# A change to a kernel

A Trainium2 kernel in raw Bass. Each change is traced through the code before it is run; then its result is given, and at the end why.

## The inputs

From the reference program:

~~~python
kernel_name = 'mk_vit_tower_d2_tok_img768_r4_ec25e6'
~~~

The reference program's inputs, by name, type and shape:

~~~text
x: float32 [16, 3, 96, 96]
L0_tok_ln1_g: float32 [768]
L0_tok_ln1_b: float32 [768]
L0_tok_W: float32 [768, 192]
L0_tok_b: float32 [192]
L0_tok_ln2_g: float32 [192]
L0_tok_ln2_b: float32 [192]
L0_tok_cls_token: float32 [192]
L0_tok_pos_embed: float32 [1, 37, 192]
L0_attn_log_slope: float32 [12]
L0_attn_Wq: float32 [192, 192]
L0_attn_Wk: float32 [192, 192]
L0_attn_Wv: float32 [192, 192]
L0_attn_Wo: float32 [192, 192]
L0_attn_Wg1: float32 [192, 16]
L0_attn_Wg2: float32 [16, 192]
L0_attn_ln_w: float32 [192]
L0_attn_ln_b: float32 [192]
L0_ffn_norm1_w: float32 [192]
L0_ffn_w_qkv: float32 [192, 1152]
L0_ffn_w_out: float32 [768, 192]
L0_ffn_norm2_w: float32 [192]
L0_ffn_w_router: float32 [192, 16]
L0_ffn_w_gate_up: float32 [16, 192, 768]
L0_ffn_w_down: float32 [16, 384, 192]
L1_attn_w_qkv: float32 [576, 192]
L1_attn_g_qkv: float32 [192]
L1_attn_w_proj: float32 [192, 192]
L1_attn_g_proj: float32 [192]
L1_ffn_gate_weight: float32 [8, 192]
L1_ffn_gate_bias: float32 [8]
L1_ffn_w1: float32 [8, 128, 192]
L1_ffn_w2: float32 [8, 192, 128]
L1_ffn_w3: float32 [8, 128, 192]
L1_ffn_sw1: float32 [128, 192]
L1_ffn_sw2: float32 [192, 128]
L1_ffn_sw3: float32 [128, 192]
~~~

## The kernel

This version passes the check below. Parts that the changes do not touch are left out, as marked.

~~~python
from contextlib import ExitStack
import numpy as np
import concourse.bass as bass
from concourse import mybir
ALU = mybir.AluOpType
ACT = mybir.ActivationFunctionType
AX = mybir.AxisListType
F32 = mybir.dt.float32
BF16 = mybir.dt.bfloat16
U32 = mybir.dt.uint32
IMAGES = 16
PATCHES = 36
SEQ = PATCHES + 1
PER_TILE = 3
ROWS = PER_TILE * SEQ
TILES = -(-IMAGES // PER_TILE)
GROUP = 3
GROUPS = TILES // GROUP
COLS = GROUP * ROWS
TOKENS = IMAGES * SEQ
PITCH = 112
PADDED = TILES * PITCH
E = 192
KH = E // 2
PD = 768
PCH = PD // 128
HEADS = 12
HD1 = E // HEADS
HD2 = 64
KV = 3
REP = HEADS // KV
EXPERTS0, FF0 = 16, 384
EXPERTS1, FF1 = 8, 128
# ... lines 34 to 36 left out
BLOCK = 128
ASSIGNED = 2 * TOKENS
BLOCKS = (ASSIGNED + EXPERTS0 * (BLOCK - 1)) // BLOCK
# ... lines 40 to 42 left out
STAGES = {"first": range(EXPERTS0 + 3), "late": range(EXPERTS0 + 3, BLOCKS)}
# ... lines 44 to 48 left out
CONST_AT = {}
# ... lines 50 to 63 left out
def live_cols(g):
    return min(COLS, TOKENS - g * COLS)
# ... lines 66 to 72 left out
def vit_tower(nc, consts, patches, w_patch, ln1_gb, rows_e, pos_rows, cls_rows, slopes, wqk1, wv1, wo1, wg1, wg2,
              norm_cols, wqk2, wv2, wout2, wrouter0, w_gate_up, w_down, w_tern, g_tern, w_gate1, gate_bias,
              w13, w2, out):
    with ExitStack() as ctx:
        S = Semaphores(nc, ctx)
# ... lines 78 to 107 stand in the diff
        ident = const("ident")
        decay = sb("decay", [ROWS, 4, 3, ROWS])
        ident_bf = sb("ident_bf", [128, 128], BF16)
# ... lines 111 to 114 left out
        tern = sb("tern", [KH, 2, 6 * E], BF16)
# ... lines 116 to 119 left out
        area_a = sb("area_a", [128, TILES * PD])
        area_b = sb("area_b", [128, PCH * TILES * ROWS])
        area_c = sb("area_c", [128, 8 * TILES * ROWS])
        area_d = sb("area_d", [128, 12 * COLS])
        def part(area, at, rows, pattern, **sizes):
            n = 1
            for size in sizes.values():
                n *= size
# ... lines 128 to 134 stand in the diff
        mv = sb("mean_var", [ROWS, NORMS, TILES, 2])
        ve = sb("var_eps", [ROWS, NORMS, TILES])
        vt = sb("var_tmp", [ROWS, NORMS, TILES])
        rstd = sb("rstd", [ROWS, NORMS, TILES])
        y0 = sb("y0", [ROWS, TILES, E])
        z0 = sb("z0", [ROWS, TILES, E])
# ... lines 141 to 147 stand in the diff
        g1_t = part(area_d, TILES * E + HD1, KH, "n", n=TILES * ROWS)
        gate1, o1_c = (part(area_a, n * 3 * TILES * ROWS, 128, "m n", m=3, n=TILES * ROWS) for n in range(2))
        o_rows = sb("o_rows", [ROWS, TILES, E])
        PB = 3
        area_e = sb("area_e", [128, 2 * PB * HEADS * ROWS])
        p_buf = part(area_e, 0, ROWS, "s p n", s=PB, p=HEADS, n=ROWS)
        pt_buf = part(area_e, PB * HEADS * ROWS, ROWS, "s p n", s=PB, p=HEADS, n=ROWS)
        wp_sb = part(area_e, 0, 128, "c n", c=PCH, n=E)
# ... lines 156 to 163 stand in the diff
        v2 = sb("v2", [ROWS, TILES, KV, HD2])
        nmax = sb("nmax", [ROWS, TILES, HEADS])
        rsum = sb("rsum", [ROWS, TILES, HEADS])
        o2_t = patch_t
        hh = z0
        m_t = x_t
# ... lines 170 to 184 left out
        over_f = sb("over_f", [1, OVERFLOW, EXPERTS0])
        over_n = sb("over_n", [1, OVERFLOW])
        over_u = sb("over_u", [1, OVERFLOW], U32)
        used_u = sb("used_u", [1, 1], U32)
        pair_w = sb("pair_w", [ROWS, 2, TILES])
# ... lines 190 to 200 stand in the diff
        xr = xr_all[0:ROWS]
        at_position = area_d[0:ROWS, 0:TILES * BLOCK].bitcast(BF16).rearrange("p (k n) -> p k n", k=2 * TILES)
        in_block = part(area_d, TILES * BLOCK, ROWS, "k n", k=2 * TILES, n=BLOCKS)
        block_id = area_d[0:ROWS, TILES * BLOCK + 2 * TILES * BLOCKS:TILES * BLOCK + 4 * TILES * BLOCKS].bitcast(
            BF16).rearrange("p (k a n) -> p k a n", k=2 * TILES, a=2)
        silu_buf = part(area_c, 0, 128, "s n", s=2, n=TOKENS)
# ... lines 207 to 210 left out
        q_int_t = area_d[0:KH, 4 * COLS:6 * COLS].bitcast(BF16).rearrange("p (c n) -> p c n", c=2)
# ... lines 212 to 216 left out
        v3 = part(area_d, 6 * COLS, ROWS, "t h n", t=TILES, h=HEADS, n=HD1 + 1)
# ... lines 218 to 222 left out
        def by_tile(slot, width=E, rows=ROWS):
            return slot[:].rearrange("p b (s x) -> p (b s) x", s=2)[0:rows, 0:GROUP, 0:width]
        def tile_cols(t):
            return slice(t * ROWS, (t + 1) * ROWS)
        def group_tiles(g):
            return range(g * GROUP, (g + 1) * GROUP)
        def gt(g):
            return slice(g * GROUP, (g + 1) * GROUP)
        def gcols(g, n=COLS):
            return slice(g * COLS, g * COLS + n)
# ... lines 233 to 236 left out
        slot_of = {}
        ring = {"uses": 0, "freed": [[] for _ in range(RING)]}
        def take(pe, key, *freed_by):
            n = ring["uses"] % RING
            for s, value in ring["freed"][n]:
                pe.wait_ge(S[s], value)
            ring["freed"][n] = list(freed_by)
            ring["uses"] += 1
            slot_of[key] = psum[n]
            return psum[n]
# ... lines 247 to 250 left out
        def whole_tiles(g):
            at = g * COLS
            return out[at:at + WHOLE[g] * ROWS, :].rearrange("(t p) n -> p t n", p=ROWS)
        def late_needed(engine):
            used = engine.value_load(used_u[0:1, 0:1], min_val=0, max_val=OVERFLOW)
            return used > len(STAGES["first"]) - EXPERTS0
        block = ctx.enter_context(nc.Block())
        @block.tensor
        def _(pe):
# ... lines 260 to 277 stand in the diff
                for u in range(PCH // 2):
                    freed = ([("patch_t_dve", u + 1), ("patch_t_act", u + 1)] if g == 0
                             else [("patch_t_act", PCH // 2 + 2 * (u + 1))])
                    slot = take(pe, ("patch_t", g, u), *freed)
# ... lines 282 to 291 left out
                for i, t in enumerate(group_tiles(g)):
                    for c in range(PCH):
                        last = mm(by_tile(slot)[:, i, :], patch_t[:, c, tile_cols(t)], wp_sb[:, c, :],
                                  start=(c == 0), stop=(c == PCH - 1))
                last.then_inc(S["embed_done"], 1)
            pe.wait_ge(S["w_attn1_loaded"], 80)
            pe.wait_ge(S["consts_loaded"], 16)
            for g in range(GROUPS):
# ... lines 300 to 316 stand in the diff
                    slot = take(pe, ("gate1", g, u), ("gate1_tanh", 2 * g + u + 1))
                    for b, m in enumerate(parts):
                        last = mm(slot[:, b, 0:COLS], wg2_sb[:, m, :], g1_t[:, gcols(g)], start=True, stop=True)
# ... lines 320 to 329 left out
            def decay_values(t):
                slot = take(pe, ("decay_out", t), ("o1_gated", t + 1))
                pe.wait_ge(S["energy_decayed"], 2 * t + 2)
                for m in range(3):
                    for j in range(4):
                        at = t * E + (4 * m + j) * HD1
# ... lines 336 to 355 left out
            decay_values(TILES - 1)
            pe.wait_ge(S["w_attn2_loaded"], 64)
# ... lines 358 to 368 stand in the diff
                slot = take(pe, ("swap", g, u), ("qk2_sin", n + 1))
                for b in range(2):
                    last = mm(slot[:, b, 0:COLS], const("swap"), raw[:, n % 2, b, :], start=True, stop=True)
# ... lines 372 to 410 left out
            def attend2(t):
# ... lines 412 to 414 left out
                for b, at, heads, kvs in ((0, 0, 4, (0, 1)), (1, 8, 2, (2, 2))):
                    for half, kv in enumerate(kvs):
                        first = at + half * heads
# ... lines 418 to 441 left out
            for g in range(GROUPS):
                pe.wait_ge(S["x_normed"], 4 + g + 1)
                rows_to_columns(xr, g, ("m_t", g), "x_turned", ("m_t_ready", g + 1))
                pe.wait_ge(S["m_t_ready"], g + 1)
# ... lines 446 to 457 stand in the diff
                    pe.wait_ge(S["ff_hidden"], hidden_after)
                    for i, t in enumerate(group_tiles(g)):
                        rows = min(ROWS, TOKENS - t * ROWS)
                        for c in range(pieces):
                            last = mm(by_tile(slot, rows=rows)[:, i, :], hid[:, n % 2, c, t * ROWS:t * ROWS + rows],
# ... lines 463 to 467 left out
            for t in range(TILES):
                rows = min(ROWS, TOKENS - t * ROWS)
# ... lines 470 to 474 left out
            for k in range(2):
                for t in range(TILES):
                    rows = min(ROWS, TOKENS - t * ROWS)
# ... lines 478 to 482 left out
            slot = take(pe, "tern_sum", ("tern_mean_ready", 1))
            mm(slot[:, 0, 0:2], ones[0:KH, :], tern_abs[:], start=True, stop=True).then_inc(S["tern_sum_done"], 1)
            def run_blocks(when):
                blocks = STAGES[when]
                def turn_block(n):
# ... lines 488 to 507 stand in the diff
                    slot = take(pe, (when, "down", n), (f"{when}_out", n + 1))
                    for c in range(3):
                        last = mm(slot[:, 0, 0:E], hid_t[:, n % 2, c, :], wdn_sb[:, n % DOWN_SLOTS, c, :],
# ... lines 511 to 536 left out
            def project_ints(g):
# ... lines 538 to 546 left out
                for m in range(3):
                    slot = take(pe, ("qk3", g, m), ("k3_scaled", 3 * g + m + 1), ("q3_copied", 3 * g + m + 1))
                    for b in range(2):
                        for c in range(2):
                            at = b * 384 + m * 128
# ... lines 552 to 558 stand in the diff
                    slot = take(pe, ("score3", t, jp), ("below_max", 2 * t + jp + 1))
                    for b in range(2):
                        mm(slot[0:ROWS, b, 0:COLS], ident_bf[0:ROWS, 0:ROWS], on_tiles(block_bf[:], 3),
                           start=True, stop=False, skip_group_check=True)
# ... lines 563 to 568 left out
            def attend3(t):
# ... lines 570 to 573 left out
                for m in range(3):
                    for j in range(4):
                        p = 3 * j + m
                        at = (t * HEADS + 4 * m + j) * (HD1 + 1)
# ... lines 578 to 587 left out
            for t in range(TILES):
# ... lines 589 to 592 left out
                pe.wait_ge(S["v3_scaled"], t // GROUP + 1)
# ... lines 594 to 597 left out
                    attend3(t - 2)
                if t >= 3:
# ... lines 600 to 606 stand in the diff
            attend3(TILES - 1)
            turn_back3(TILES - 2)
            turn_back3(TILES - 1)
            turn_ints(0, 2)
# ... lines 611 to 620 stand in the diff
                rows_to_columns(xn, g, ("x4_t", g), "x_turned", ("x_t_ready", 4 + g + 1))
# ... lines 622 to 633 stand in the diff
                if n <= EXPERTS1:
                    feed_up(n, w13(n), x_t)
                feed_down(n - 1, w2_sb[:, order[n - 1]].unsqueeze(1), 1, n)
        @block.sync
        def _(sp):
            def load(dst, src, sem):
                sp.dma_start(dst, src).then_inc(S[sem], 16)
# ... lines 641 to 643 left out
            load(ln1_sb[:], ln1_gb, "ln1_loaded")
            for t in group_tiles(1):
                load(patch_all[:, t, :], patches[t], "patch_loaded1")
            load(wp_sb[:], w_patch.rearrange("(c p) e -> p c e", p=128), "w_patch_loaded")
            load(re_all[:], rows_e, "rows_loaded")
            load(pos_all, pos_rows, "rows_loaded")
# ... lines 650 to 668 stand in the diff
                rows = ys_dram[k * PADDED + tail:(k + 1) * PADDED, :]
                load(rows, patches[TILES - 1, PITCH - rows.shape[0]:, 0:E], "ys_blanked")
                edges = ys_dram[k * PADDED:k * PADDED + tail // PITCH * PITCH, :].rearrange("(t p) n -> t p n", p=PITCH)
                load(edges[:, ROWS, :], patches[0:TILES - 1, ROWS, 0:E], "ys_blanked")
            def expert_of(b):
                return b if b < EXPERTS0 else overflow_expert[b - EXPERTS0]
            def load_up(when, n):
# ... lines 676 to 683 stand in the diff
                        sp.wait_ge(S[f"{when}_down"], n - DOWN_SLOTS + 1)
                    load(wdn_sb[:, n % DOWN_SLOTS], w_down[expert_of(STAGES[when][n])].rearrange("(c p) n -> p c n", p=128),
                         f"{when}_down_loaded{n % DOWN_SLOTS}")
            def first_weights(when):
                for n in range(UP_SLOTS):
                    load_up(when, n)
                    load_down(when, n)
            def stream_blocks(when):
                for n in range(len(STAGES[when])):
                    load_up(when, n + UP_SLOTS)
                    load_down(when, n + UP_SLOTS)
            sp.wait_ge(S["attended"], TILES)
            first_weights("first")
# ... lines 697 to 703 stand in the diff
            stream_blocks("first")
            for n in range(YB):
                sp.wait_ge(S[f"first_stored{n}"], 16 * len(STAGES["first"][n::YB]))
            with sp.If(late):
                first_weights("late")
                stream_blocks("late")
                for n in range(YB):
                    sp.wait_ge(S[f"late_stored{n}"], 16 * len(STAGES["late"][n::YB]))
            sp.wait_ge(S["ys_blanked"], 64)
            for g in range(GROUPS):
                for k in range(2):
# ... lines 715 to 723 stand in the diff
                    sp.dma_start(whole_tiles(g)[p:q], h[3][p:q, g * GROUP:g * GROUP + WHOLE[g], :]).then_inc(S["stored"], 16)
            sp.wait_ge(S["stored"], 16 * (2 * GROUPS + 2))
        @block.gpsimd
        def _(pool):
# ... lines 728 to 751 left out
            nc.gpsimd.tensor_copy(before_bf[:], const("before"))
            nc.gpsimd.tensor_copy(ident_bf[:], ident).then_inc(S["masks_made"], 1)
# ... lines 754 to 782 left out
            def route_blocks(when):
                blocks = STAGES[when]
                def gather(n):
                    if n < len(blocks):
                        if n >= XB:
                            pool.wait_ge(S[f"{when}_turned"], n - XB + 1)
                        nc.gpsimd.indirect_dma_start(
                            xb[:, n % XB, :], None, xs_dram,
                            bass.IndirectOffsetOnAxis(ap=source_u[:, blocks[n]:blocks[n] + 1], axis=0)).then_inc(
                                S[f"{when}_in{n % XB}"], 16)
                for n in range(XB):
                    gather(n)
                for n in range(len(blocks)):
                    gather(n + XB)
                    pool.wait_ge(S[f"{when}_out"], n + 1)
# ... lines 798 to 804 stand in the diff
            with pool.If(late):
                route_blocks("late")
# ... lines 807 to 812 left out
        def _(act):
            fn = nc.scalar.activation
# ... lines 815 to 824 left out
            for hd in range(HEADS):
                last = fn(decay[:, hd % 4, hd // 4, :], const("ahead", ROWS), ACT.Exp, scale=slope_sb[:, hd:hd + 1])
# ... lines 827 to 833 stand in the diff
                    act.wait_ge(S["qk1_done"], 3 * g + m + 1)
                    fn(qk1[:, :, m, gcols(g)], slot_of[("qk1", g, m)][:, :, 0:COLS], ACT.Silu).then_inc(S["qk1_silu"], 1)
                act.wait_ge(S["v1_done"], g + 1)
                fn(v1[:, gt(g), :], by_tile(slot_of[("v1", g)]), ACT.Silu).then_inc(S["v1_silu"], 1)
                act.wait_ge(S["g1_done"], g + 1)
                fn(g1_t[:, gcols(g)], slot_of[("g1", g)][0:KH, 0, 0:COLS], ACT.Copy).then_inc(S["g1_copied"], 1)
                for u, parts in enumerate((slice(0, 2), slice(2, 3))):
                    act.wait_ge(S["gate1_done"], 2 * g + u + 1)
                    fn(gate1[:, parts, gcols(g)], slot_of[("gate1", g, u)][:, 0:2 - u, 0:COLS], ACT.Tanh,
                       scale=0.5).then_inc(S["gate1_tanh"], 1)
            act.wait_ge(S["norm_cols_loaded"], 16)
# ... lines 845 to 851 stand in the diff
                    n = 4 * g + u
                    act.wait_ge(S["qk2_done"], n + 1)
# ... lines 854 to 856 left out
                    fn(raw[:, n % 2], slot_of[("qk2", g, u)][:, :, 0:COLS], ACT.Copy).then_inc(S["qk2_raw"], 1)
                act.wait_ge(S["v2_done"], g + 1)
                src = by_tile(slot_of[("v2", g)])
# ... lines 860 to 862 left out
            def exps(n, unit, heads, src):
# ... lines 864 to 866 left out
                for i in range(heads):
                    at = 8 * unit + i
# ... lines 869 to 871 left out
            def turned_probs(n):
# ... lines 873 to 875 left out
                fn(pt_buf[:, n % PB, 8:12, :], slot_of[("probs_t", n, 1)][0:ROWS, 0, 0:4 * ROWS].rearrange(
                    "p (i x) -> p i x", x=ROWS), ACT.Copy).then_inc(S["probs_t_act"], 1)
# ... lines 878 to 893 left out
            columns2(TILES - 2)
            columns2(TILES - 1)
# ... lines 896 to 902 stand in the diff
            fn(pair_w[:, 1, :], rt[0][:, :, 0], ACT.Exp).then_inc(S["router_exp"], 1)
            def run_blocks(when):
                blocks = STAGES[when]
                def block_columns(n):
                    act.wait_ge(S[f"{when}_turned"], n + 1)
# ... lines 908 to 914 stand in the diff
                for n in range(len(blocks)):
                    if n + 1 < len(blocks):
                        block_columns(n + 1)
                    act.wait_ge(S[f"{when}_up"], 2 * n + 1)
# ... lines 919 to 927 left out
            def silu(n):
                act.wait_ge(S["ff_up"], 2 * n + 1)
                if n >= 2:
                    act.wait_ge(S["ff_hidden"], n - 1)
# ... lines 932 to 934 left out
                last.then_inc(S["ff_silu"], 1)
# ... lines 936 to 942 left out
            def scales_and_queries(g):
                int_columns(g, g)
                act.wait_ge(S["dq_done"], 3 * g + 3)
                fn(dq[:, gcols(g)], slot_of[("dq", g)][:, 0, 0:COLS], ACT.Copy).then_inc(S["dq_ready"], 1)
                for m in range(3):
                    act.wait_ge(S["qk3_done"], 3 * g + m + 1)
                    fn(qk3[:, 0, m, gcols(g)], slot_of[("qk3", g, m)][:, 0, 0:COLS], ACT.Copy).then_inc(S["q3_copied"], 1)
            def columns3(t):
# ... lines 951 to 953 left out
                fn(o3_c[:, t % 2, :], slot_of[("attend3", t)][:, 0, 0:COLS], ACT.Copy).then_inc(S["o3_columns"], 1)
            for g in range(GROUPS):
                scales_and_queries(g)
            for t in range(TILES):
                n = TILES + t
                for jp in range(2):
                    act.wait_ge(S["below_max"], 2 * t + jp + 1)
                    p = p_buf[:, (TILES + n) % PB, 6 * jp:6 * jp + 6, :]
                    fn(p, p, ACT.Exp, scale=q_scale[:, t:t + 1]).then_inc(S["probs"], 1)
# ... lines 963 to 980 left out
            act.wait_ge(S["ff_added"], GROUPS * (EXPERTS1 + 1))
# ... lines 982 to 985 left out
        def _(dve):
# ... lines 987 to 1056 left out
            v.tensor_tensor(flat, flat, on_tiles(keep, HEADS), ALU.mult).then_inc(S["decay_ready"], 1)
# ... lines 1058 to 1125 left out
            def negative_max(n, unit, src, per):
                dve.wait_ge(S["score_done"], 2 * n + unit + 1)
                at = (8 if n < TILES else 6) * unit
                dst = nmax[:, n % TILES, at:at + 2 * per].rearrange("p (b i) -> p b i", b=2)
# ... lines 1130 to 1143 left out
            for t in range(TILES):
                for u, per in enumerate((4, 2)):
                    src = slot_of[("score2", t, u)][0:ROWS, :, 0:per * ROWS].rearrange("p b (i x) -> p b i x", x=ROWS)
                    negative_max(t, u, src, per).then_inc(S["nmax_ready"], 1)
# ... lines 1148 to 1159 left out
            for g in range(GROUPS):
                dve.wait_ge(S["logits0_done"], g + 1)
                v.tensor_copy(lg[:, gt(g), :], by_tile(slot_of[("logits0", g)], EXPERTS0)).then_inc(S["logits0_copied"], 1)
# ... lines 1163 to 1248 left out
            v.tensor_scalar(tern[:], tern_f[:], -1.0, None, ALU.max).then_inc(S["tern_ready"], 1)
            def run_blocks(when):
                blocks = STAGES[when]
                for n in range(len(blocks) + 1):
                    if n < len(blocks):
                        dve.wait_ge(S[f"{when}_up"], 2 * n + 2)
# ... lines 1255 to 1257 left out
                        v.tensor_tensor(hid_t[:, n % 2].rearrange("p c n -> p (c n)"), sb_silu[:, n % 2, :],
                                        slot_of[(when, "up", n)][:, 1, 0:3 * BLOCK], ALU.mult).then_inc(S[f"{when}_hidden"], 1)
                    if n >= 1:
                        dve.wait_ge(S[f"{when}_down"], n)
                        if n > YB:
                            dve.wait_ge(S[f"{when}_stored{(n - 1) % YB}"], 16 * ((n - 1) // YB))
                        v.tensor_copy(yb[:, (n - 1) % YB, :], slot_of[(when, "down", n - 1)][:, 0, 0:E]).then_inc(
# ... lines 1265 to 1268 left out
            with dve.If(late):
                for n in range(YB):
                    dve.wait_ge(S[f"first_stored{n}"], 16 * len(STAGES["first"][n::YB]))
                run_blocks("late")
            dve.wait_ge(S["h2_base"], 2)
            def hidden(n, buffer, piece):
                dve.wait_ge(S["ff_silu"], n + 1)
                dve.wait_ge(S["ff_up"], 2 * n + 2)
# ... lines 1277 to 1280 left out
                last.then_inc(S["ff_hidden"], 1)
            def add_expert(n, dst, weight):
                for g in range(GROUPS):
                    dve.wait_ge(S["ff_down"], GROUPS * n + g + 1)
                    for i, t in enumerate(group_tiles(g)):
                        rows = min(ROWS, TOKENS - t * ROWS)
# ... lines 1287 to 1310 left out
            def h2_rows(g):
                dve.wait_ge(S[f"tokens_back{g}"], 32)
                for k in range(2):
                    for t in group_tiles(g):
                        rows = min(ROWS, TOKENS - t * ROWS)
# ... lines 1316 to 1329 left out
            def keys_and_values3(g):
# ... lines 1331 to 1335 left out
                dve.wait_ge(S["v3_done"], g + 1)
                src = by_tile(slot_of[("v3", g)])
# ... lines 1338 to 1340 left out
                last.then_inc(S["v3_scaled"], 1)
            def below_max3(t):
# ... lines 1343 to 1345 left out
                for jp in range(2):
                    src = slot_of[("score3", t, jp)][0:ROWS, :, 0:COLS].rearrange("p b (i x) -> p b i x", x=ROWS)
# ... lines 1348 to 1352 left out
            def scaled3(t):
                dve.wait_ge(S["o3_turned"], t + 1)
                src = slot_of[("o3_rows", t)][0:ROWS, 0, 0:384].rearrange("p (i d) -> p i d", d=32)
# ... lines 1356 to 1380 left out
            def h3_rows(g):
                dve.wait_ge(S["attn3_done"], g + 1)
                src = by_tile(slot_of[("attn3", g)])
# ... lines 1384 to 1386 left out
                last.then_inc(S["h3_ready"], 1)
                dve.wait_ge(S["h3_ready"], g + 1)
# ... lines 1389 to 1398 left out
            h3_rows(0)
            normalise(LN_H3, 0, xn[:, gt(0), :], h[3][:, gt(0), :]).then_inc(S["x_normed"], 1)
# ... lines 1401 to 1407 stand in the diff
            pairs = rt[0][:, :, 0:8].rearrange("p t (g e) -> p t g e", e=2)
            after(v.memset(rt[1][:], MASKED))
            after(v.tensor_tensor(rt[1][:, :, 0:4], pairs[:, :, :, 0], pairs[:, :, :, 1], ALU.add))
# ... lines 1411 to 1443 left out
def constants():
    c = np.zeros((128, CONST_WIDTH), np.float32)
    def put(name, value):
        at, width = CONST_AT[name]
# ... lines 1448 to 1452 left out
    same = r[:, None] // SEQ == r[None, :] // SEQ
# ... lines 1454 to 1482 left out
def kernel(**inputs):
# ... lines 1484 to 1495 left out
    def on_rows(w):
        return np.broadcast_to(w, (PITCH,) + w.shape)
    def padded_heads(w):
# ... lines 1499 to 1509 stand in the diff
        "w_patch": channels_first(a["L0_tok_W"]),
        "ln1_gb": ln1.reshape(2, PCH, 128).transpose(2, 0, 1),
        "rows_e": on_rows(np.stack([a["L0_tok_b"], a["L0_tok_ln2_g"], a["L0_tok_ln2_b"], a["L0_attn_ln_w"],
                                    a["L0_attn_ln_b"]])),
# ... lines 1514 to 1539 stand in the diff
    for name, value in arrays.items():
        arrays[name] = value = np.ascontiguousarray(value)
        args.append(nc.dram_tensor(name, value.shape, mybir.dt.from_np(value.dtype), kind="ExternalInput").ap())
    out = nc.dram_tensor("out", (TOKENS, E), F32, kind="ExternalOutput").ap()
# ... lines 1544 to 1546 left out
~~~

## The check

Each version is built for the chip and then run in the instruction-level simulator with its race detector on. The run must end, and the outputs must be finite and agree with the reference within bounds. A version can fail by a data race, a semaphore race, a deadlock, NaN or inf, wrong values, a read of memory that it has not written, or a refusal by the build. The simulator fills memory that was never written with NaN and refuses most reads of bytes that still belong to an earlier tile. The race detector takes semaphore waits and drains, with what follows from them, as order. Queue order serves between TensorE's matmuls and transposes, except in the row-tile case below; on another engine it does not order a compute instruction's write after an earlier compute instruction's read, whatever the distance. It also counts as data races, when nothing orders them, two engines on one PSUM bank and 32-partition quadrant, reads included; two matmuls from different row tiles of one tiling mode into one bank and quadrant; and two Pool instructions in which different Q7 cores both read or both write the same 16 partitions, the cores being counted from each operand's start partition. A wait on an engine's compute instruction covers its earlier compute instructions. Most reads of SBUF or PSUM bytes last written under another tensor's name are refused, padding included.

## Change 1, to the kernel above

~~~diff
--- before.py
+++ after.py
@@ -78,30 +78,31 @@
         def sb(name, shape, dt=F32):
             return ctx.enter_context(nc.sbuf_tensor(name, shape, dt))
         c_sb = sb("consts_sb", [128, CONST_WIDTH])
-        xs_dram = nc.dram_tensor("xs_dram", (PADDED, E), F32, kind="Internal").ap()
+        xs_dram = nc.dram_tensor("xs_dram", (PADDED, 256), F32, kind="Internal").ap()
         ys_dram = nc.dram_tensor("ys_dram", (2 * PADDED + SLOTS, E), F32, kind="Internal").ap()
         ln1_sb = sb("ln1_gb_sb", [128, 2, PCH])
         re_all = sb("rows_e_sb", [PITCH, 5, E])
         re_sb = re_all[0:ROWS]
         slope_all = sb("slope_sb", [PITCH, HEADS])
         slope_sb = slope_all[0:ROWS]
-        wqk1_sb = sb("wqk1_sb", [KH, 2, 2, 3, 128])
-        wv1_sb = sb("wv1_sb", [KH, 2, E])
+        wqk1_sb = sb("wqk1_sb", [128, 3, 3, 128])
+        wv1_sb = sb("wv1_sb", [128, 2, E])
         wo1_sb = sb("wo1_sb", [128, 3, E])
-        wg1_sb = sb("wg1_sb", [KH, 2, KH])
+        wg1_sb = sb("wg1_sb", [128, 2, KH])
         wg2_sb = sb("wg2_sb", [KH, 3, 128])
-        ncol_sb = sb("norm_cols_sb", [KH, 2, 2])
-        wqk2_sb = sb("wqk2_sb", [KH, 2, 8, 128])
-        wv2_sb = sb("wv2_sb", [KH, 2, E])
+        ncol_sb = sb("norm_cols_sb", [128, 2, 2])
+        wqk2_sb = sb("wqk2_sb", [128, 4, 3, 128])
+        wv2_sb = sb("wv2_sb", [128, 2, E])
         wout2_sb = sb("wout2_sb", [128, 6, E])
-        wr0_sb = sb("wr0_sb", [KH, 2, EXPERTS0])
+        wr0_sb = sb("wr0_sb", [128, 2, EXPERTS0])
         wt_sb = sb("w_tern_sb", [KH, 2, 5 * E + E])
         gt_all = sb("g_tern_sb", [PITCH, 2, E])
         gt_sb = gt_all[0:ROWS]
-        wr1_sb = sb("wr1_sb", [KH, 2, EXPERTS1])
+        wr1_sb = sb("wr1_sb", [128, 2, EXPERTS1])
         gb_all = sb("gate_bias_sb", [PITCH, EXPERTS1])
         gb_sb = gb_all[0:ROWS]
         UP_SLOTS, DOWN_SLOTS = 3, 4
+        FULL = 2 * FF0
         def const(name, rows=128):
             at, width = CONST_AT[name]
             return c_sb[0:rows, at:at + width]
@@ -128,7 +129,7 @@
             return area[0:rows, at:at + n].rearrange(f"rows ({pattern}) -> rows {pattern}", **sizes)
         patch_all = part(area_a, 0, PITCH, "t n", t=TILES, n=PD)
         patch_x = patch_all[0:ROWS]
-        w13_sb = part(area_a, 0, KH, "c e n", c=2, e=EXPERTS1 + 1, n=2 * FF1)
+        w13_sb = part(area_a, 0, 128, "e s n", e=EXPERTS1 + 1, s=3, n=FF1)
         patch_t = part(area_b, 0, 128, "c n", c=PCH, n=TILES * ROWS)
         w2_sb = part(area_b, 0, FF1, "e n", e=EXPERTS1 + 1, n=E)
         stats = sb("stats", [ROWS, TILES, 2, 6])
@@ -141,7 +142,7 @@
         h = [sb(f"h{n}", [ROWS, TILES, E]) for n in range(3)]
         h.append(h[0])
         xn = sb("xn", [ROWS, TILES, E])
-        x_t = sb("x_t", [KH, 2, TILES * ROWS])
+        x_t = sb("x_t", [128, 2, TILES * ROWS])
         qk1 = part(area_c, 0, 128, "a m n", a=2, m=3, n=TILES * ROWS)
         v1 = part(area_d, 0, ROWS, "t n", t=TILES, n=E)
         v1_wide = area_d[0:ROWS, 0:TILES * E + HD1]
@@ -156,8 +157,8 @@
         pos_all, cls_all = (area_e[0:PITCH, (PCH + n) * E:(PCH + n + 1) * E] for n in range(2))
         pos_sb, cls_sb = pos_all[0:ROWS], cls_all[0:ROWS]
         gm_rows, add_rows = (area_e[0:ROWS, (PCH + n) * E:(PCH + n + 1) * E] for n in (2, 3))
-        wgu_sb = part(area_e, 0, KH, "s c n", s=UP_SLOTS, c=2, n=2 * FF0)
-        wdn_sb = part(area_e, UP_SLOTS * 4 * FF0, 128, "s c n", s=DOWN_SLOTS, c=3, n=E)
+        wgu_sb = part(area_e, 0, 128, "s n", s=UP_SLOTS, n=3 * FF0)
+        wdn_sb = part(area_e, UP_SLOTS * 3 * FF0, 128, "s c n", s=DOWN_SLOTS, c=3, n=E)
         x2 = y0
         raw, rsin, rcos = (part(area_d, 4 * n * COLS, 128, "s b n", s=2, b=2, n=COLS) for n in range(3))
         qk2 = part(area_c, 0, 128, "m n", m=8, n=TILES * ROWS)
@@ -190,11 +191,11 @@
         rt = [sb(f"rt{n}", [ROWS, TILES, EXPERTS0]) for n in range(6)]
         rden = sb("rden", [ROWS, TILES, 2])
         XB, YB = 4, 3
-        xb = part(area_c, 0, 128, "s n", s=XB, n=E)
-        xb_t = part(area_c, XB * E, KH, "s c n", s=2, c=2, n=BLOCK)
-        sb_silu = part(area_c, XB * E + 512, 128, "s n", s=2, n=FF0)
-        hid_t = part(area_c, XB * E + 512 + 2 * FF0, 128, "s c n", s=2, c=3, n=BLOCK)
-        yb = part(area_c, XB * E + 512 + 4 * FF0, 128, "s n", s=YB, n=E)
+        xb = part(area_c, 0, 128, "s n", s=XB, n=256)
+        xb_t = part(area_c, XB * 256, 128, "s c n", s=2, c=2, n=BLOCK)
+        sb_silu = part(area_c, XB * 256 + 512, 128, "s n", s=2, n=FF0)
+        hid_t = part(area_c, XB * 256 + 512 + 2 * FF0, 128, "s c n", s=2, c=3, n=BLOCK)
+        yb = part(area_c, XB * 256 + 512 + 4 * FF0, 128, "s n", s=YB, n=E)
         yg_all = part(area_c, 8 * TILES * ROWS - 2 * TILES * E, PITCH, "k t n", k=2, t=TILES, n=E)
         yg = yg_all[0:ROWS]
         xr_all = part(area_d, 2 * TILES * E, PITCH, "t n", t=TILES, n=E)
@@ -260,18 +261,41 @@
             mm, tr = nc.tensor.matmul, nc.tensor.transpose
             def rows_to_columns(src, g, key, ready, *freed_by):
                 slot = take(pe, key, *freed_by)
-                for c in range(2):
-                    for i, t in enumerate(group_tiles(g)):
-                        last = tr(slot[0:KH, c, i * ROWS:(i + 1) * ROWS], src[:, t, c * KH:(c + 1) * KH],
-                                  ident[0:ROWS, 0:ROWS])
+                for i, t in enumerate(group_tiles(g)):
+                    at = slice(i * ROWS, (i + 1) * ROWS)
+                    tr(slot[:, 0, at], src[:, t, 0:128], ident[0:ROWS, 0:ROWS])
+                    for half in range(2):
+                        last = mm(slot[64 * half:64 * half + 64, 1, at], src[:, t, 128:E], ident[0:ROWS, 0:ROWS],
+                                  start=True, stop=True)
                 last.then_inc(S[ready], 1)
             def project_rows(lhs, w, g, key, ready, *freed_by):
                 slot = take(pe, key, *freed_by)
                 for i, t in enumerate(group_tiles(g)):
+                    dst = by_tile(slot, w.shape[2])[:, i, :]
+                    half = slice(64 * (i % 2), 64 * (i % 2) + 64)
+                    whole_first = i != 1
+                    for whole in (whole_first, not whole_first):
+                        rows, c = (slice(0, 128), 0) if whole else (half, 1)
+                        last = mm(dst, lhs[rows, c, tile_cols(t)], w[rows, c, :], start=(whole == whole_first),
+                                  stop=(whole != whole_first))
+                last.then_inc(S[ready], 1)
+            def project_ints_rows(w, g, key, ready, *freed_by):
+                slot = take(pe, key, *freed_by)
+                for i, t in enumerate(group_tiles(g)):
                     for c in range(2):
-                        last = mm(by_tile(slot, w.shape[2])[:, i, :], lhs[:, c, tile_cols(t)], w[:, c, :],
+                        last = mm(by_tile(slot, w.shape[2])[:, i, :], q_int_t[:, c, tile_cols(t)], w[:, c, :],
                                   start=(c == 0), stop=(c == 1))
                 last.then_inc(S[ready], 1)
+            def packed_pairs(pairs, columns):
+                for outs, w in pairs:
+                    for b in range(2):
+                        mm(outs[b], w[:, b, :], columns[:, 0, :], start=True, stop=False, skip_group_check=True)
+                for outs, w in pairs:
+                    for b in range(2):
+                        half = slice(64 * b, 64 * b + 64)
+                        last = mm(outs[b], w[half, 2, :], columns[half, 1, :], start=False, stop=True,
+                                  skip_group_check=True)
+                return last
             pe.wait_ge(S["ident_loaded"], 16)
             for g in range(GROUPS):
                 pe.wait_ge(S["patch_normed"], g + 1)
@@ -300,17 +324,16 @@
                 pe.wait_ge(S["x_normed"], g + 1)
                 rows_to_columns(xn, g, ("x0_t", g), "x_turned", ("x_t_ready", g + 1))
                 pe.wait_ge(S["x_t_ready"], g + 1)
+                pairs = []
                 for m in range(3):
                     slot = take(pe, ("qk1", g, m), ("qk1_silu", 3 * g + m + 1))
-                    for b in range(2):
-                        for c in range(2):
-                            last = mm(slot[:, b, 0:COLS], wqk1_sb[:, c, b, m, :], x_t[:, c, gcols(g)],
-                                      start=(c == 0), stop=(c == 1))
-                    last.then_inc(S["qk1_done"], 1)
+                    pairs.append(((slot[:, 0, 0:COLS], slot[:, 1, 0:COLS]), wqk1_sb[:, m]))
+                packed_pairs(pairs, x_t[:, :, gcols(g)]).then_inc(S["qk1_done"], 3)
                 project_rows(x_t, wv1_sb, g, ("v1", g), "v1_done", ("v1_silu", g + 1))
                 slot = take(pe, ("g1", g), ("g1_copied", g + 1))
-                for c in range(2):
-                    last = mm(slot[0:KH, 0, 0:COLS], wg1_sb[:, c, :], x_t[:, c, gcols(g)], start=(c == 0), stop=(c == 1))
+                for c, rows in enumerate((128, 64)):
+                    last = mm(slot[0:KH, 0, 0:COLS], wg1_sb[0:rows, c, :], x_t[0:rows, c, gcols(g)], start=(c == 0),
+                              stop=(c == 1))
                 last.then_inc(S["g1_done"], 1)
                 pe.wait_ge(S["g1_copied"], g + 1)
                 for u, parts in enumerate(((0, 1), (2,))):
@@ -358,11 +381,8 @@
             def project_qk2(g, u):
                 n = 4 * g + u
                 slot = take(pe, ("qk2", g, u), ("qk2_raw", n + 1))
-                for b in range(2):
-                    for c in range(2):
-                        last = mm(slot[:, b, 0:COLS], wqk2_sb[:, c, 2 * u + b, :], x_t[:, c, gcols(g)],
-                                  start=(c == 0), stop=(c == 1))
-                last.then_inc(S["qk2_done"], 1)
+                packed_pairs([((slot[:, 0, 0:COLS], slot[:, 1, 0:COLS]), wqk2_sb[:, u])],
+                             x_t[:, :, gcols(g)]).then_inc(S["qk2_done"], 1)
             def swap_qk2(g, u):
                 n = 4 * g + u
                 pe.wait_ge(S["qk2_raw"], n + 1)
@@ -446,12 +466,18 @@
                 project_rows(m_t, wr0_sb, g, ("logits0", g), "logits0_done", ("logits0_copied", g + 1))
             def feed_up(n, w, columns):
                 for part in range(2):
-                    slot = take(pe, ("ff", n, part), ("ff_silu" if part == 0 else "ff_hidden", n + 1))
-                    for c in range(2):
-                        for g in range(GROUPS):
-                            last = mm(slot[:, g, 0:live_cols(g)], w(c, part), columns[:, c, gcols(g, live_cols(g))],
-                                      start=(c == 0), stop=(c == 1))
-                    last.then_inc(S["ff_up"], 1)
+                    take(pe, ("ff", n, part), ("ff_silu" if part == 0 else "ff_hidden", n + 1))
+                gate, up = slot_of[("ff", n, 0)], slot_of[("ff", n, 1)]
+                for g in range(GROUPS):
+                    for part, slot in enumerate((gate, up)):
+                        mm(slot[:, g, 0:live_cols(g)], w[:, part, :], columns[:, 0, gcols(g, live_cols(g))],
+                           start=True, stop=False, skip_group_check=True)
+                for g in range(GROUPS):
+                    for part, slot in enumerate((gate, up)):
+                        half = slice(64 * part, 64 * part + 64)
+                        last = mm(slot[:, g, 0:live_cols(g)], w[half, 2, :], columns[half, 1, gcols(g, live_cols(g))],
+                                  start=False, stop=True, skip_group_check=True)
+                last.then_inc(S["ff_up"], 2)
             def feed_down(n, down, pieces, hidden_after):
                 for g in range(GROUPS):
                     slot = take(pe, ("down", n, g), ("ff_added", GROUPS * n + g + 1))
@@ -488,20 +514,25 @@
                     pe.wait_ge(S[f"{when}_in{n % XB}"], 16 * (n // XB + 1))
                     slot = take(pe, (when, "turned", n), (f"{when}_columns", n + 1))
                     for c in range(2):
-                        last = tr(slot[0:KH, 0, c * BLOCK:(c + 1) * BLOCK], xb[:, n % XB, c * KH:(c + 1) * KH], ident)
+                        last = tr(slot[:, 0, c * BLOCK:(c + 1) * BLOCK], xb[:, n % XB, c * 128:(c + 1) * 128], ident)
                     last.then_inc(S[f"{when}_turned"], 1)
                 def block_up(n):
                     pe.wait_ge(S[f"{when}_columns"], n + 1)
                     pe.wait_ge(S[f"{when}_up_loaded{n % UP_SLOTS}"], 16 * (n // UP_SLOTS + 1))
                     slot = take(pe, (when, "up", n), (f"{when}_hidden", n + 1))
+                    w = wgu_sb[:, n % UP_SLOTS, :]
                     for gate_or_up in range(2):
                         for m in range(FF0 // 128):
                             at = gate_or_up * FF0 + m * 128
-                            for c in range(2):
-                                last = mm(slot[:, gate_or_up, m * BLOCK:(m + 1) * BLOCK],
-                                          wgu_sb[:, n % UP_SLOTS, c, at:at + 128], xb_t[:, n % 2, c, :],
-                                          start=(c == 0), stop=(c == 1))
-                        last.then_inc(S[f"{when}_up"], 1)
+                            mm(slot[:, gate_or_up, m * BLOCK:(m + 1) * BLOCK], w[:, at:at + 128], xb_t[:, n % 2, 0, :],
+                               start=True, stop=False, skip_group_check=True)
+                    for m in range(FF0 // 128):
+                        at = FULL + m * 128
+                        for gate_or_up in range(2):
+                            half = slice(64 * gate_or_up, 64 * gate_or_up + 64)
+                            last = mm(slot[:, gate_or_up, m * BLOCK:(m + 1) * BLOCK], w[half, at:at + 128],
+                                      xb_t[half, n % 2, 1, :], start=False, stop=True, skip_group_check=True)
+                    last.then_inc(S[f"{when}_up"], 2)
                 def block_down(n):
                     pe.wait_ge(S[f"{when}_hidden"], n + 1)
                     pe.wait_ge(S[f"{when}_down_loaded{n % DOWN_SLOTS}"], 16 * (n // DOWN_SLOTS + 1))
@@ -552,7 +583,7 @@
                             last = mm(slot[:, b, 0:COLS], tern[:, c, at:at + 128], q_int_t[:, c, gcols(g)],
                                       start=(c == 0), stop=(c == 1))
                     last.then_inc(S["qk3_done"], 1)
-                project_rows(q_int_t, tern[:, :, 768:960], g, ("v3", g), "v3_done", ("v3_scaled", g + 1))
+                project_ints_rows(tern[:, :, 768:960], g, ("v3", g), "v3_done", ("v3_scaled", g + 1))
             def masked_scores3(t):
                 n = TILES + t
                 for jp in range(2):
@@ -600,7 +631,7 @@
                     turn_back3(t - 3)
             def project_out3(g):
                 pe.wait_ge(S["ints_t_ready"], 2 + g + 1)
-                project_rows(q_int_t, tern[:, :, 960:1152], g, ("attn3", g), "attn3_done", ("h3_ready", g + 1))
+                project_ints_rows(tern[:, :, 960:1152], g, ("attn3", g), "attn3_done", ("h3_ready", g + 1))
             turn_probs(TILES, TILES - 1)
             turn_back3(TILES - 3)
             attend3(TILES - 2)
@@ -611,10 +642,10 @@
             project_out3(0)
             turn_ints(1, 3)
             project_out3(1)
-            pe.wait_ge(S["w_ff1_loaded"], 80)
+            pe.wait_ge(S["w_ff1_loaded"], 64)
             order = [EXPERTS1] + list(range(EXPERTS1))
             def w13(n):
-                return lambda c, part: w13_sb[:, c, order[n], part * FF1:(part + 1) * FF1]
+                return w13_sb[:, order[n]]
             shared = []
             for g in range(GROUPS):
                 pe.wait_ge(S["x_normed"], 6 + g + 1)
@@ -622,12 +653,9 @@
                 if not shared:
                     shared = [take(pe, ("ff", 0, part), ("ff_silu" if part == 0 else "ff_hidden", 1)) for part in range(2)]
                 pe.wait_ge(S["x_t_ready"], 4 + g + 1)
-                for part in range(2):
-                    for c in range(2):
-                        last = mm(shared[part][:, g, 0:live_cols(g)], w13(0)(c, part), x_t[:, c, gcols(g, live_cols(g))],
-                                  start=(c == 0), stop=(c == 1))
-                    if g == GROUPS - 1:
-                        last.then_inc(S["ff_up"], 1)
+                last = packed_pairs([([slot[:, g, 0:live_cols(g)] for slot in shared], w13(0))],
+                                    x_t[:, :, gcols(g, live_cols(g))])
+            last.then_inc(S["ff_up"], 2)
             for g in range(GROUPS):
                 project_rows(x_t, wr1_sb, g, ("logits1", g), "logits1_done", ("logits1_sigmoid", g + 1))
             for n in range(1, EXPERTS1 + 2):
@@ -650,19 +678,19 @@
             load(cls_all, cls_rows, "rows_loaded")
             load(c_sb[:, 128:], consts[:, 128:], "consts_loaded")
             load(slope_all[:], slopes, "slopes_loaded")
-            load(wqk1_sb[:], wqk1.rearrange("(c p) a m n -> p c a m n", p=KH), "w_attn1_loaded")
-            load(wv1_sb[:], wv1.rearrange("(c p) n -> p c n", p=KH), "w_attn1_loaded")
+            load(wqk1_sb[:], wqk1, "w_attn1_loaded")
+            load(wv1_sb[:], wv1, "w_attn1_loaded")
             load(wo1_sb[:], wo1, "w_attn1_loaded")
             load(wg1_sb[:], wg1, "w_attn1_loaded")
             load(wg2_sb[:], wg2, "w_attn1_loaded")
             load(ncol_sb[:], norm_cols, "norm_cols_loaded")
-            load(wqk2_sb[:], wqk2.rearrange("(c p) m n -> p c m n", p=KH), "w_attn2_loaded")
-            load(wv2_sb[:], wv2.rearrange("(c p) n -> p c n", p=KH), "w_attn2_loaded")
+            load(wqk2_sb[:], wqk2, "w_attn2_loaded")
+            load(wv2_sb[:], wv2, "w_attn2_loaded")
             load(wout2_sb[:], wout2.rearrange("(c p) n -> p c n", p=128), "w_attn2_loaded")
-            load(wr0_sb[:], wrouter0.rearrange("(c p) n -> p c n", p=KH), "w_attn2_loaded")
+            load(wr0_sb[:], wrouter0, "w_attn2_loaded")
             load(wt_sb[:], w_tern.rearrange("(c p) n -> p c n", p=KH), "w_tern_loaded")
             load(gt_all[:], g_tern, "g_tern_loaded")
-            load(wr1_sb[:], w_gate1.rearrange("(c p) n -> p c n", p=KH), "w_ff1_loaded")
+            load(wr1_sb[:], w_gate1, "w_ff1_loaded")
             load(gb_all[:], gate_bias, "w_ff1_loaded")
             tail = (TILES - 1) * PITCH + TOKENS - (TILES - 1) * ROWS
             for k in range(2):
@@ -676,8 +704,7 @@
                 if n < len(STAGES[when]):
                     if n >= UP_SLOTS:
                         sp.wait_ge(S[f"{when}_up"], 2 * (n - UP_SLOTS + 1))
-                    load(wgu_sb[:, n % UP_SLOTS], w_gate_up[expert_of(STAGES[when][n])].rearrange("(c p) n -> p c n", p=KH),
-                         f"{when}_up_loaded{n % UP_SLOTS}")
+                    load(wgu_sb[:, n % UP_SLOTS], w_gate_up[expert_of(STAGES[when][n])], f"{when}_up_loaded{n % UP_SLOTS}")
             def load_down(when, n):
                 if n < len(STAGES[when]):
                     if n >= DOWN_SLOTS:
@@ -697,7 +724,9 @@
             for g in range(GROUPS):
                 sp.wait_ge(S["x_normed"], 4 + g + 1)
                 rows = xs_dram[g * GROUP * PITCH:(g + 1) * GROUP * PITCH, :]
-                sp.dma_start(rows.rearrange("(t p) n -> p t n", p=PITCH), xr_all[:, gt(g), :]).then_inc(S["rows_out"], 16)
+                rows = rows.rearrange("(t p) n -> p t n", p=PITCH)
+                sp.dma_start(rows[:, :, 0:E], xr_all[:, gt(g), :]).then_inc(S["rows_out"], 16)
+                sp.dma_start(rows[:, :, E:256], xr_all[:, gt(g), 128:E]).then_inc(S["rows_out"], 16)
             sp.wait_ge(S["slots_ready"], 1)
             late = late_needed(sp)
             overflow_expert = [sp.value_load(over_u[0:1, n:n + 1], min_val=0, max_val=EXPERTS0 - 1) for n in range(OVERFLOW)]
@@ -715,9 +744,8 @@
                     at = k * PADDED + g * GROUP * PITCH
                     load(yg_all[:, k, gt(g), :],
                          ys_dram[at:at + GROUP * PITCH, :].rearrange("(t p) n -> p t n", p=PITCH), f"tokens_back{g}")
-            for c in range(2):
-                load(w13_sb[:, c], w13.rearrange("e (c p) n -> c p e n", p=KH)[c], "w_ff1_loaded")
-            load(w2_sb[:], w2.rearrange("e p n -> p e n"), "w_ff1_loaded")
+            load(w13_sb[:], w13, "w_ff1_loaded")
+            load(w2_sb[:], w2, "w_ff1_loaded")
             for g in range(GROUPS):
                 sp.wait_ge(S["ff_added"], GROUPS * (EXPERTS1 + 1) - (GROUPS - 1 - g))
                 for p, q in ((0, 96), (96, ROWS)):
@@ -798,7 +826,7 @@
                     nc.gpsimd.indirect_dma_start(
                         ys_dram, bass.IndirectOffsetOnAxis(ap=dest_u[:, blocks[n]:blocks[n] + 1], axis=0),
                         yb[:, n % YB, :], None).then_inc(S[f"{when}_stored{n % YB}"], 16)
-            pool.wait_ge(S["rows_out"], 16 * GROUPS)
+            pool.wait_ge(S["rows_out"], 32 * GROUPS)
             pool.wait_ge(S["slots_ready"], 1)
             late = late_needed(pool)
             route_blocks("first")
@@ -827,7 +855,7 @@
             last.then_inc(S["decay_exp"], 1)
             def columns(key, turned, n, g, dst, ready):
                 act.wait_ge(S[turned], n)
-                fn(dst[:, :, gcols(g)], slot_of[key][0:KH, :, 0:COLS], ACT.Copy).then_inc(S[ready], 1)
+                fn(dst[:, :, gcols(g)], slot_of[key][:, :, 0:COLS], ACT.Copy).then_inc(S[ready], 1)
             for g in range(GROUPS):
                 columns(("x0_t", g), "x_turned", g + 1, g, x_t, "x_t_ready")
                 for m in range(3):
@@ -845,7 +873,7 @@
             for g in range(GROUPS):
                 act.wait_ge(S["x_turned"], 2 + g + 1)
                 for c in range(2):
-                    last = fn(x_t[:, c, gcols(g)], slot_of[("x1_t", g)][0:KH, c, 0:COLS], ACT.Copy,
+                    last = fn(x_t[:, c, gcols(g)], slot_of[("x1_t", g)][:, c, 0:COLS], ACT.Copy,
                               scale=ncol_sb[:, c, 0:1])
                 last.then_inc(S["x_t_ready"], 1)
                 for u in range(4):
@@ -896,7 +924,7 @@
             for g in range(GROUPS):
                 act.wait_ge(S["x_turned"], 4 + g + 1)
                 for c in range(2):
-                    last = fn(m_t[:, c, gcols(g)], slot_of[("m_t", g)][0:KH, c, 0:COLS], ACT.Copy,
+                    last = fn(m_t[:, c, gcols(g)], slot_of[("m_t", g)][:, c, 0:COLS], ACT.Copy,
                               scale=ncol_sb[:, c, 1:2])
                 last.then_inc(S["m_t_ready"], 1)
             act.wait_ge(S["top0_ready"], 1)
@@ -908,7 +936,7 @@
                     if n >= 2:
                         act.wait_ge(S[f"{when}_up"], 2 * (n - 1))
                     for c in range(2):
-                        last = fn(xb_t[:, n % 2, c, :], slot_of[(when, "turned", n)][0:KH, 0, c * BLOCK:(c + 1) * BLOCK],
+                        last = fn(xb_t[:, n % 2, c, :], slot_of[(when, "turned", n)][:, 0, c * BLOCK:(c + 1) * BLOCK],
                                   ACT.Copy, scale=ncol_sb[:, c, 1:2])
                     last.then_inc(S[f"{when}_columns"], 1)
                 block_columns(0)
@@ -1401,7 +1429,7 @@
             h3_rows(1)
             normalise(LN_H3, 1, xn[:, gt(1), :], h[3][:, gt(1), :]).then_inc(S["x_normed"], 1)
             hidden(0, 0, 0)
-            dve.wait_ge(S["w_ff1_loaded"], 80)
+            dve.wait_ge(S["w_ff1_loaded"], 64)
             dve.wait_ge(S["logits1_sigmoid"], 2)
             score = lg[:, :, 0:EXPERTS1]
             after(v.tensor_tensor(rt[0][:, :, 0:8], score, on_tiles(gb_sb[:], TILES), ALU.add))
@@ -1499,11 +1527,16 @@
         p = np.zeros((w.shape[0], HEADS, 32), np.float32)
         p[:, :, :HD1] = w.reshape(w.shape[0], HEADS, HD1)
         return p.reshape(w.shape[0], 3, 128)
+    def folded(w):
+        return np.stack([w[0:128], np.concatenate([w[128:E], w[128:E]])], axis=1)
+    def paired(first, second):
+        return np.stack([first[0:128], second[0:128], np.concatenate([first[128:E], second[128:E]])], axis=-2)
     qkv2 = a["L0_ffn_w_qkv"].reshape(E, HEADS + 2 * KV, HD2)
     pair_heads = [(0, 4), (1, 5), (2, 6), (3, 7), (8, 9), (10, 11), (12, 13), (14, 14)]
     wqk2 = np.stack([np.concatenate([qkv2[:, p], qkv2[:, q]], axis=1) for p, q in pair_heads], axis=1)
     row_heads = [0, 4, 1, 5, 2, 6, 3, 7, 8, 9, 10, 11]
     qkv3 = a["L1_attn_w_qkv"].T
+    gate_up = a["L0_ffn_w_gate_up"]
     arrays = {
         "consts": constants(),
         "patches": np.pad(patches.reshape(TILES, ROWS, PD), ((0, 0), (0, PITCH - ROWS), (0, 0))),
@@ -1514,26 +1547,27 @@
         "pos_rows": np.pad(np.concatenate([pos] * PER_TILE), ((0, PITCH - ROWS), (0, 0))),
         "cls_rows": np.pad(cls_rows.reshape(ROWS, E), ((0, PITCH - ROWS), (0, 0))),
         "slopes": on_rows(a["L0_attn_log_slope"]),
-        "wqk1": np.stack([padded_heads(a["L0_attn_Wq"]), padded_heads(a["L0_attn_Wk"])], axis=1),
-        "wv1": a["L0_attn_Wv"],
+        "wqk1": paired(padded_heads(a["L0_attn_Wq"]), padded_heads(a["L0_attn_Wk"])),
+        "wv1": folded(a["L0_attn_Wv"]),
         "wo1": padded_heads(a["L0_attn_Wo"].T).transpose(2, 1, 0),
-        "wg1": np.pad(a["L0_attn_Wg1"], ((0, 0), (0, KH - 16))).reshape(2, KH, KH).transpose(1, 0, 2),
+        "wg1": folded(np.pad(a["L0_attn_Wg1"], ((0, 0), (0, KH - 16)))),
         "wg2": np.pad(padded_heads(a["L0_attn_Wg2"]), ((0, KH - 16), (0, 0), (0, 0))),
-        "norm_cols": np.stack([a["L0_ffn_norm1_w"], a["L0_ffn_norm2_w"]]).reshape(2, 2, KH).transpose(2, 1, 0),
-        "wqk2": wqk2,
-        "wv2": qkv2[:, HEADS + KV:].reshape(E, E),
+        "norm_cols": folded(np.stack([a["L0_ffn_norm1_w"], a["L0_ffn_norm2_w"]], axis=1)),
+        "wqk2": paired(wqk2[:, 0::2], wqk2[:, 1::2]),
+        "wv2": folded(qkv2[:, HEADS + KV:].reshape(E, E)),
         "wout2": a["L0_ffn_w_out"].reshape(HEADS, HD2, E)[row_heads].reshape(HEADS * HD2, E),
-        "wrouter0": a["L0_ffn_w_router"],
-        "w_gate_up": a["L0_ffn_w_gate_up"],
+        "wrouter0": folded(a["L0_ffn_w_router"]),
+        "w_gate_up": np.concatenate([gate_up[:, 0:128], np.concatenate([gate_up[:, 128:E, 0:FF0], gate_up[:, 128:E, FF0:]],
+                                                                       axis=1)], axis=2),
         "w_down": a["L0_ffn_w_down"],
         "w_tern": np.concatenate([padded_heads(qkv3[:, :E]).reshape(E, 384), padded_heads(qkv3[:, E:2 * E]).reshape(E, 384),
                                   qkv3[:, 2 * E:], a["L1_attn_w_proj"].T], axis=1),
         "g_tern": on_rows(np.stack([a["L1_attn_g_qkv"], a["L1_attn_g_proj"]])),
-        "w_gate1": a["L1_ffn_gate_weight"].T,
+        "w_gate1": folded(a["L1_ffn_gate_weight"].T),
         "gate_bias": on_rows(a["L1_ffn_gate_bias"]),
-        "w13": np.concatenate([np.concatenate([a["L1_ffn_w1"], a["L1_ffn_sw1"][None]]).transpose(0, 2, 1),
-                               np.concatenate([a["L1_ffn_w3"], a["L1_ffn_sw3"][None]]).transpose(0, 2, 1)], axis=2),
-        "w2": np.concatenate([a["L1_ffn_w2"], a["L1_ffn_sw2"][None]]).transpose(0, 2, 1),
+        "w13": paired(np.concatenate([a["L1_ffn_w1"], a["L1_ffn_sw1"][None]]).transpose(2, 0, 1),
+                      np.concatenate([a["L1_ffn_w3"], a["L1_ffn_sw3"][None]]).transpose(2, 0, 1)),
+        "w2": np.concatenate([a["L1_ffn_w2"], a["L1_ffn_sw2"][None]]).transpose(2, 0, 1),
     }
     nc = _bacc.Bacc("TRN2", target_bir_lowering=False, num_devices=1)
     args = []
~~~

### Trace

1. Diff hunks in order.
 - Buffers: `xs_dram` grows to 256 columns. `wqk1_sb`, `wv1_sb`, `wg1_sb`, `ncol_sb`, `wqk2_sb`, `wv2_sb`, `wr0_sb`, `wr1_sb` and `x_t` go from 96 to 128 partitions. `w13_sb`, `wgu_sb`, `wdn_sb`, `xb`, `xb_t`, `sb_silu`, `hid_t` and `yb` are laid out anew.
 - `rows_to_columns`: a 128-wide transpose to bank 0, and two 64-column identity matmuls to bank 1.
 - `project_rows`: a K=128 matmul and a K=64 matmul on partition half `i % 2`, with the order swapped at `i == 1`. `project_ints_rows` keeps the old form, and `packed_pairs` is new.
 - qk1, g1, qk2, `feed_up`, `block_up` and the shared expert use the packed form, with semaphore increments merged to 3 or 2.
 - Loads: host-shaped weights, `w_ff1_loaded` 80 to 64, and a second `rows_out` DMA per group with the wait at `32 * GROUPS`.
 - ScalarE copies read 128 partitions. Host arrays become `folded` and `paired`.

2. Layouts. `w13_sb` takes 9·3·128 = 3456 floats of `area_a`'s 6·768 = 4608. `area_e`: 3·1152 + 4·576 = 5760, within 2·3·12·111 = 7992. `area_c`: `xb` 0–1024, `xb_t` to 1536, `sb_silu` to 2304, `hid_t` to 3072, `yb` to 3648. `yg_all` starts at 5328 − 2304 = 3024, so it now overlaps the end of `hid_t` as well as `yb`. Can the return load overwrite `hid_t` while it is being read? The load follows the waits on every `first_stored{n}` (and the late ones); each store follows its output copy, which follows the down matmul that read `hid_t`. The chain covers it.

3. Gather padding. Columns 192 to 255 of `xs_dram` are read by the block gather. Who writes them? `sp.dma_start(rows[:, :, E:256], xr_all[:, gt(g), 128:E])` writes 64 columns from 64, over all 112 rows of each tile. Two DMAs of 16 for each of two groups give 64, and Pool waits for `32 * GROUPS` = 64. All increments are needed, so the wait has one meaning. The duplicate puts channels 128–191 on both halves after the second transpose.

4. `rows_to_columns`. The transposes write `slot[:, 0, at]`, all 128 partitions. The matmuls have K = 111 and write partitions 0–63 and 64–127 of bank 1. Could these two collide? They are column tiles on disjoint partitions, not row tiles, and the Trainium skill's PSUM page says different column tiles may access one bank with disjoint partitions. Each is a complete product with `start=True`, so cleared bits lose no sum. All 128 partitions read by `fn(dst[:, :, gcols(g)], slot_of[key][:, :, 0:COLS], ...)` are written.

5. `packed_pairs` for qk1. Three slots of two banks are taken. First six K=128 matmuls, all `start=True`, each into its own bank. Then for each pair, half 0–63 goes into bank b=0 and half 64–127 into bank b=1. Adjacent halves always have different banks: for m=0 `slot[:,0]` then `slot[:,1]`, for m=1 another slot. One group per bank, so the `start` flags clear nothing live. `qk1_done` gains 3 at once; ScalarE's waits 3g+1, 3g+2 and 3g+3 are all met, after all the matmuls.

6. `project_rows`, first call: v1 at g = 0, width 192. `by_tile` is `rearrange("p b (s x) -> p (b s) x", s=2)`. With 2 KiB banks of 512 floats, index 0 is bank 0 columns 0–255, index 1 is bank 0 columns 256–511, index 2 is bank 1.
 - i = 0: `whole_first = i != 1` is True. The order is K=128, then `half` = 0–63, into bank 0.
 - i = 1: `whole_first` is False. The order is `half` = 64–127 with `start=True`, then K=128, into bank 0.
 - i = 2: K=128, then half 0–63, into bank 1.

 The issue order is therefore W0, H0 (rows 0–63, bank 0), H1 (rows 64–127, bank 0), W1, W2, H2.

7. Is anything between H0 and H1? Both are K=64 matmuls with M = 111 output partitions, so both cover quadrants 0–3 of bank 0. One sits in the row tile at 0 and the other in the row tile at 64, both of the 64-row tiling mode. No full-array matmul lies between them: the swap at i = 1 removes it. The only increment is `last.then_inc(S[ready], 1)` after the loop, and no `pe.wait_ge` is in the loop. Disjoint columns do not help; the PSUM page reports error or silently wrong sums for two TensorE writes from different row tiles of one mode into one bank and quadrant, and says software must synchronise them. Queue order does not serve across row tiles under the check. So H0 and H1 are unordered.

8. Is it met for certain? Trip i=0 to i=1 is the same for every group and every call: v1, v2, logits0 (16 wide), logits1 (8 wide). With the narrow widths the tiles still start 256 columns apart, again in one bank. The pair is fixed by program order, not by timing. `project_ints_rows` is unaffected, as it uses K=96 throughout.

9. Remaining places. `feed_up` and the shared expert: gate half 0–63 and up half 64–127 go to different slots, and the next g is in another bank. `block_up` alternates `slot[:, 0]` (half 0) and `slot[:, 1]` (half 64), so the two row tiles stay in different banks.
 But `block_up` opens three groups per bank: each first matmul `start=True` clears the whole bank's bits, m=0, 1, 2, before the second passes. Does the second pass of m=0 then overwrite? By the PSUM page the `start` of m=1 and m=2 clears m=0's bits, so its later `start=False` matmul would overwrite the sum from channels 0–127. Only m=2 accumulates properly. This would be wrong values in the expert outputs, but it comes far later than v1.

10. Counts. `w_ff1_loaded`: wr1, gate bias, w13, w2 give 4·16 = 64, on both engines. `first_up` gains 2 per block, so waits at 2n+1, 2n+2 and 2(n−1) hold. `ff_up` likewise.

11. Weighing. The H0/H1 pair in bank 0 is present on every schedule and is met in the first `project_rows` call, in the first attention layer. The cleared bits in `block_up` would give wrong values, but only in the expert stage, after that. The forecast is a data race: a PSUM bank conflict between two row tiles.

Verdict before the run: it fails with a data race (chance of passing: 4 in 100).

### Result

The version failed with a data race.

~~~text
PsumBankConflict: PSUM bank conflict (core 0): PE WRITE(slot0) and the earlier PE WRITE(slot0) both use PSUM bank 0, partitions 0-31, and nothing orders them: the earlier instruction is PE instruction #95 and engine PE is only synchronized with PE instructions through #81. PSUM collision: two Tensor Engine matmuls from different row tiles (stationary operands at SBUF partitions 0 and 64, tiling mode 64x128) write the same PSUM bank quadrant (partitions 0-110 and 0-110) without ordering. The PE array runs different row tiles of one tiling mode concurrently; on trn2 this is NRT error 1004 (PSUM_COLLISION) at 4 or more fp32 columns per matmul and silently wrong sums at 1-2 columns.
Prior Instruction I-171 :  PE Matmult out=[dt.float32@slot0_set:[[1024, 111], [1, 192]]] in=[dt.float32@wv1_sb_set+192:[[384, 64], [1, 192]], dt.float32@x_t_set+666:[[1332, 64], [1, 111]]] start_tensor_calc=False stop_tensor_calc=True tile_size=(64, 128) tile_position=(0, 0) 
Current Instruction I-172 :  PE Matmult out=[dt.float32@slot0_set+256:[[1024, 111], [1, 192]]] in=[dt.float32@wv1_sb_set+24768:[[384, 64], [1, 192]], dt.float32@x_t_set+86025:[[1332, 64], [1, 111]]] start_tensor_calc=True stop_tensor_calc=False tile_size=(64, 128) tile_position=(64, 0) 
~~~

## Trying a fix

Step 7 found it: I-171 and I-172 are H0 and H1 of `project_rows`, stationary at partitions 0 and 64, both in `slot0` bank 0. The tiles sharing a bank need one row tile, so `half` becomes fixed. Step 9's `start` fault in `block_up` is mended too.

~~~diff
--- before.py
+++ after.py
@@ -273,5 +273,5 @@
                 for i, t in enumerate(group_tiles(g)):
                     dst = by_tile(slot, w.shape[2])[:, i, :]
-                    half = slice(64 * (i % 2), 64 * (i % 2) + 64)
+                    half = slice(0, 64)
                     whole_first = i != 1
                     for whole in (whole_first, not whole_first):
@@ -526,5 +526,5 @@
                             at = gate_or_up * FF0 + m * 128
                             mm(slot[:, gate_or_up, m * BLOCK:(m + 1) * BLOCK], w[:, at:at + 128], xb_t[:, n % 2, 0, :],
-                               start=True, stop=False, skip_group_check=True)
+                               start=(m == 0), stop=False, skip_group_check=True)
                     for m in range(FF0 // 128):
                         at = FULL + m * 128
~~~

Every K=64 matmul of `project_rows` now sits in the row tile at 0, so queue order serves; the folded halves are equal, so values stay. In `block_up`, m=0 clears each bank once; m=1 and m=2 overwrite their own columns, and the second pass adds to all three. No count or size changes. The risk is a fault in a later stage or a left-out line, such as how `turn_ints` fills its columns. A pass is likely. Chance of passing: 87 in 100.

The patched version passed the check.

The pass confirms the two hunks together; neither was run alone, so the `start=(m == 0)` hunk is not proven by a run, and the patched version was not run on a chip. The first hunk cures the fault with no wait added. It gives up the alternation of halves in `project_rows`, whose matmuls no longer read the copies on partitions 64–127. `packed_pairs`, `feed_up` and `block_up` keep theirs, and no printed place needs a further repair.

## Why change 1 failed

The deciding rule comes from the message and from the Trainium skill's PSUM page: software must order writes from different row tiles of one tiling mode into one bank and quadrant, and disjoint columns do not help. Before the change both channel pieces in `project_rows` had K=96 and started at partition 0, so no two row tiles of one mode met there. A chip would meet the fault too: the message names error 1004, at widths of 4 or more columns, and here it is 192.

The second hunk concerns a separate rule of that page. A first matmul clears the written-bits of its whole bank in the quadrants it writes, and a later matmul without the flag overwrites where the bit is clear. Before the change each `m` in `block_up` finished its sum before the next one started. With all first halves issued ahead, only the first one in each bank may carry the flag.

The trace in hindsight. Steps 6 to 8 decided it, and they hold. One false step: step 1 lists g1 among the packed forms and says the increments are merged to 3 or 2. The g1 loop, `for c, rows in enumerate((128, 64))`, is not packed, and the increments of `g1_done` and `qk2_done` stay at 1; the forecast does not rest on this. The second fault, of step 9, was not reached by the failing run. The patched version has `start=(m == 0)` there and passes, which agrees with the step, though the wrong values were never seen in a run. Step 2 leans partly on left-out lines, the increments of `first_down` and `first_out`.

To carry over. When a K-remainder is split over partition halves 0–63 and 64–127, write out the issue order and check that no two half-height matmuls from different row tiles write the same PSUM bank and quadrant, even in disjoint columns, unless something between them orders them. They need not be adjacent to collide.
